# A change to a kernel

A Trainium2 kernel in raw Bass. Each change is traced through the code before it is run; then its result is given, and at the end why.

## The inputs

From the reference program:

~~~python
kernel_name = 'mk_seq_postln_d1_jaxref_r4_5f6fe2'
~~~

The reference program's inputs, by name, type and shape:

~~~text
L0_attn_x: float32 [2, 2048, 256]
L0_attn_Wq: float32 [256, 1024]
L0_attn_Wk: float32 [256, 1024]
L0_attn_Wv: float32 [256, 1024]
L0_attn_Wproj: float32 [1024, 256]
L0_attn_q_rms_w: float32 [64]
L0_attn_k_rms_w: float32 [64]
L0_attn_omega: float32 [16]
L0_attn_u: float32 [16, 64]
L0_ffn_w1_w: float32 [1024, 256]
L0_ffn_w1_s: float32 [1024]
L0_ffn_w2_w: float32 [1024, 256]
L0_ffn_w2_s: float32 [1024]
L0_ffn_h1_w: float32 [1024, 1024]
L0_ffn_h1_s: float32 [1024]
L0_ffn_h2_w: float32 [1024, 1024]
L0_ffn_h2_s: float32 [1024]
L0_ffn_w3_w: float32 [256, 1024]
L0_ffn_w3_s: float32 [256]
~~~

## The kernel

This version passes the check below. Parts that the changes do not touch are left out, as marked.

~~~python
import concourse.bass as bass
from concourse import mybir
from contextlib import ExitStack
F32 = mybir.dt.float32
F32R = mybir.dt.float32r
I32 = mybir.dt.int32
ACT = mybir.ActivationFunctionType
ALU = mybir.AluOpType
AX = mybir.AxisListType
B, T, C = 2, 2048, 256
H, D = 16, 64
HID = 1024
P = 128
TT = T // P
KC = C // P
QB = 512
NQB = T // QB
TQ = QB // P
# ... lines 19 to 21 left out
CV = CB + 2
WCOLS = CV + 2 * D
NBIAS = 4
R_BIAS, R_SHIFT = D, 96
VCOLS = D + 2
HEADS = B * H
PAIRS = HEADS // 2
UNITS = [(qb, kt) for qb in range(NQB) for kt in range(TQ * (qb + 1))]
# ... lines 30 to 35 stand in the diff
HT = TT // 2
NXT = TT // 2
NTURN = NQB
SQ = 32
# ... lines 40 to 44 left out
def maxes_to(qb):
    return sum(1 for qt, _ in MAXES if qt // TQ <= qb)
def mode_of(v):
    qb, kt = UNITS[v]
    if kt - TQ * qb >= TQ // 2:
        return "F"
    return "F" if kt < TQ * qb and kt % TQ == TQ - 1 else "P"
MODES = [mode_of(v) for v in range(NU)]
# ... lines 53 to 58 stand in the diff
        extra.append((when, len(extra), step))
    for j in range(NXT):
        if j < 2:
            at(-9.5 + 0.01 * j, "x in", 0, j)
        at(-9.0 + 0.01 * j, "x", 0, j)
        at(H - 2.50 + 0.07 * j, "x in", 1, j)
        at(H - 2.38 + 0.07 * j, "x", 1, j)
    for p in range(PAIRS):
# ... lines 67 to 81 left out
        for s in range(2):
            n = 2 * p + s
            first = t0 - 0.66 if s == 0 else t0 + 0.015
# ... lines 85 to 88 left out
            for i, when in enumerate(turns):
                at(when, "turn", n, i)
            start, end = (turns[0] + 0.13, t0 + 0.24) if s == 0 else (t0 + 0.27, t0 + 1.08)
            for v, (qt, kc) in enumerate(MAXES):
                qb = qt // TQ
                when = max(start + (end - start) * v / (NM - 1), turns[qb] + 0.13)
                at(when, "max", n, v)
# ... lines 96 to 101 stand in the diff
        while extra and extra[0][0] <= until:
            step = extra.pop(0)[2]
            steps.append(step)
# ... lines 105 to 107 left out
    length = [min(TQ, TQ * (qb + 1) - kt) for qb, kt in UNITS]
    for u in range(HEADS * NU + LAG_LO):
# ... lines 110 to 126 left out
        last = u - LAG
        if last >= 0 and last < HEADS * NU:
            n, v = divmod(last, NU)
            qb, kt = UNITS[v]
            if kt == TQ * (qb + 1) - 1:
                steps.append(("take", n, qb))
                if qb == 0 and n:
                    steps.append(("sums", n - 1))
# ... lines 135 to 144 stand in the diff
            return ctx.enter_context(nc.sbuf_tensor(name, shape, dt))
        def pb(name):
# ... lines 147 to 164 stand in the diff
        x_rows = [sb(f"x_rows{i}", [P, 2, C]) for i in range(2)]
        k_split = [sb(f"k_split{i}", [P, T], F32R) for i in range(2)]
        k_ext = [sb(f"k_ext{i}", [P, T], F32R) for i in range(2)]
        q_ext = [sb(f"q_ext{i}", [P, T], F32R) for i in range(2)]
        q_max = [sb(f"q_max{i}", [P, T], F32R) for i in range(2)]
        q_twice = [sb(f"q_twice{i}", [P, QB], F32R) for i in range(Q_RING)]
        bias = [sb(f"bias{i}", [P, TT, NQB]) for i in range(2)]
        away = sb("away", [P, TT, NQB])
        key_no = sb("key_no", [P, TT])
# ... lines 174 to 181 stand in the diff
        gx, ge, gs, gp_sum = (sb(f"gate_{i}", [P, 2, TT]) for i in ("x", "e", "s", "sum"))
        c_all = sb("c_all", [P, 2, TT])
        bias_in = sb("bias_in", [P, 2, 2, 2, TT], F32R)
        bias_out = sb("bias_out", [P, P])
        kq_hi = [sb(f"kq_hi{i}", [P, QB], F32R) for i in range(2)]
        kq_lo = [sb(f"kq_lo{i}", [P, QB], F32R) for i in range(2)]
        maxes = sb("maxes", [P, TT, NQB])
# ... lines 189 to 207 left out
        ps_v = [pb(f"ps_v{i}") for i in range(2)]
# ... lines 209 to 226 left out
        pj_full = sem("pj_full")
        pj_raw = sem("pj_raw")
        pj_free = sem("pj_free")
        ss_done = sem("ss_done")
        root = sem("root")
# ... lines 232 to 235 left out
        v_done = sem("v_done")
        bias_done = sem("bias_done")
        tr_full = sem("tr_full")
# ... lines 239 to 253 left out
        lo_by = {"P": sem("lo_by_gp"), "D": sem("lo_by_dve")}
        pv_hi = sem("pv_hi")
        pv_lo = sem("pv_lo")
        y_done = sem("y_done")
# ... lines 258 to 264 stand in the diff
        GATE = 3 + 2 * GATE_PARTS
        ROOT = 3 + 3 * (ROOT_PARTS - 1)
        def units_before(n, qb):
# ... lines 268 to 317 left out
        def _(sp):
# ... lines 319 to 323 left out
            for step in steps:
# ... lines 325 to 369 left out
                if step[0] == "twice":
                    n, qb = step[1:]
                    s, grp = n % 2, n * NQB + qb
                    cols = slice(qb * QB, (qb + 1) * QB)
                    turned(sp, n, qb)
                    if grp >= Q_RING:
                        sp.wait_ge(st_full, units_before(*divmod(grp - Q_RING, NQB)))
                    for half_rows in (slice(0, D), slice(D, P)):
                        sp.dma_start(q_twice[grp % Q_RING][half_rows, :].bitcast(F32),
                                     q_max[s][0:D, cols].bitcast(F32)).then_inc(q_dup[grp % Q_RING], 16)
                if step[0] == "shift":
                    n, qb = step[1:]
                    grp = n * NQB + qb
                    sp.wait_ge(shifted, grp + 1)
                    for a in range(P // SQ):
                        row = q_ext[n % 2][R_SHIFT:R_SHIFT + 1, qb * QB:(qb + 1) * QB].bitcast(F32).rearrange("o (t p) -> o t p", t=TQ)
                        sp.dma_start(row[:, :, a * SQ:(a + 1) * SQ], shift_rows[grp % 2][a * SQ:a * SQ + TQ, :]).then_inc(row_in[grp % 2], 16)
                if step[0] == "take":
# ... lines 388 to 394 stand in the diff
                        sp.wait_ge(y_out_done[i], 16 * NQB // 2 * (n + 1))
                    sp.dma_start(sums[:, n % 2, :], yt_dram[n, D, :].rearrange("(p t) -> p t", p=P)).then_inc(sums_in[n % 2], 16)
                if step[0] == "sums out":
# ... lines 398 to 405 stand in the diff
            def link(ins):
                made[0] += 1
                ins.then_inc(s_cg, 1)
                gp.wait_ge(s_cg, made[0])
            link(nc.gpsimd.memset(ident[:], 0.0))
            link(nc.gpsimd.affine_select(out=ident[:], in_=ident[:], compare_op=ALU.not_equal, fill=1.0, base=0,
                                        pattern=[[-1, P]], channel_multiplier=1))
# ... lines 413 to 421 left out
            link(nc.gpsimd.affine_select(out=mask_f, in_=mask_f, compare_op=ALU.is_ge, fill=NEG,
                                        base=0, pattern=[[1, P]], channel_multiplier=-1))
            link(nc.gpsimd.affine_select(out=mask_row[:, QB - P:QB], in_=mask_row[:, QB - P:QB], compare_op=ALU.is_ge, fill=NEG,
                                        base=0, pattern=[[-1, P]], channel_multiplier=1))
# ... lines 426 to 443 left out
            for step in steps:
                if step[0] == "weights":
# ... lines 446 to 452 left out
                    for k in range(KC):
                        gp.wait_ge(w_first, KC * p + k + 1)
                        nc.gpsimd.tensor_tensor(w_lo[:, k, :], w_in[:, k, :], w_hi[:, k, :].bitcast(F32), ALU.subtract).then_inc(w_done, 1)
                if step[0] == "values in":
                    n, i = step[1:]
                    s, rows = n % 2, slice(i % 2 * HT, (i % 2 + 1) * HT)
                    v = raw[:, :, CV + s * D:CV + (s + 1) * D]
                    if i == 0:
                        gp.wait_ge(pj_free, TT * (n // 2 + 1))
                        if n >= 2:
                            gp.wait_ge(pv_hi, NU * (n - 1))
                            gp.wait_ge(pv_lo, count_of("PD", NU * (n - 1)))
                    if i < 2:
                        nc.gpsimd.tensor_tensor(v_main[s][:, rows, 0:D], v[:, rows, :], one[:, 0:1].unsqueeze(2).broadcast_to([P, HT, D]), ALU.mult).then_inc(v_hi, 1)
                    elif i < 4:
                        gp.wait_ge(v_hi, 2 * n + i - 1)
                        nc.gpsimd.tensor_tensor(v_rest[s][:, rows, 0:D], v[:, rows, :], v_main[s][:, rows, 0:D].bitcast(F32), ALU.subtract).then_inc(v_done, 1)
                    else:
                        nc.gpsimd.tensor_tensor(v_full[s][:, :, :, 0:D], v.rearrange("p (g t) d -> p g t d", t=TQ)[:, :, TQ // 2:, :],
                                                one[:, 0:1].unsqueeze(2).unsqueeze(3).broadcast_to([P, NQB, TQ // 2, D]), ALU.mult).then_inc(v_done, 1)
                if step[0] == "values":
# ... lines 474 to 479 stand in the diff
            def softplus_start():
                act.wait_ge(s_cv, 7)
                nc.scalar.activation(ge[:, 0, :], gs[:, 0, :], ACT.Exp).then_inc(s_ce, 1)
            for step in steps:
                if step[0] == "x":
# ... lines 485 to 488 left out
                    nc.scalar.activation(xt_hi[:, :, j * 2 * P:(j + 1) * 2 * P],
                                         bank[:].rearrange("p (k t) -> p k t", k=KC), ACT.Copy).then_inc(xt_first, 1)
                    if i == NXT - 1:
                        softplus_start()
                if step[0] == "project":
                    p, t = step[1:]
                    act.wait_ge(pj_full, TT * p + t + 1)
# ... lines 496 to 539 left out
        def _(dve):
# ... lines 541 to 605 left out
            for step in steps:
# ... lines 607 to 719 left out
                if step[0] == "most":
                    n, qb = step[1:]
                    dve.wait_ge(mx_free, NM * n + maxes_to(qb))
                    grp = n * NQB + qb
                    if grp >= 2:
                        dve.wait_ge(shifted, grp - 1)
                    nc.vector.tensor_reduce(neg_max[grp % 2][:, 0:TQ], maxes[:, qb * TQ:(qb + 1) * TQ, 0:qb + 1],
                                            AX.X, ALU.max, negate=True).then_inc(nm_done, 1)
                if step[0] == "shift":
                    n, qb = step[1:]
                    grp = n * NQB + qb
                    dve.wait_ge(nm_done, grp + 1)
                    if grp >= 2:
                        dve.wait_ge(row_in[grp % 2], 16 * (P // SQ) * (grp // 2))
                    nc.vector.transpose(shift_rows[grp % 2][:], neg_max[grp % 2][:].bitcast(F32)).then_inc(shifted, 1)
# ... lines 735 to 738 left out
                if step[0] == "take":
                    n, qb = step[1:]
                    grp = n * NQB + qb
                    dve.wait_ge(pv_hi, units_before(n, qb))
# ... lines 743 to 749 stand in the diff
                    nc.vector.reciprocal(sums[:, n % 2, :], sums[:, n % 2, :]).then_inc(sums_done, 1)
        @block.tensor
        def _(pe):
            pe.wait_ge(s_cg, IDENT_MADE)
            for step in steps:
                if step[0] == "x":
# ... lines 756 to 758 left out
                    if b == 0:
                        pe.wait_ge(xb_in[j // 4], 16)
                        rows = x_first[j // 4][:, j % 4, :, :]
                    else:
                        pe.wait_ge(xr_in[j % 2], 16 * (j // 2 + 1))
                        rows = x_rows[j % 2][:]
                    if b == 1 and j == 0:
                        pe.wait_ge(pj_free, TT * (PAIRS // B))
# ... lines 767 to 770 left out
                    for k in range(KC):
                        for t in range(2):
                            last = nc.tensor.transpose(bank[:, (2 * k + t) * P:(2 * k + t + 1) * P],
# ... lines 774 to 811 left out
                if step[0] == "scores":
# ... lines 813 to 830 left out
                    if diag:
                        last = nc.tensor.matmul(ps_s[u_ % 2][:, off:off + P], ident_r[:], mask_kq[:], start=False, stop=True)
                    last.then_inc(st_full, 1)
                if step[0] == "values":
# ... lines 835 to 837 left out
                    grp = n * NQB + qb
# ... lines 839 to 842 left out
                    if kt == 0 and grp >= 2:
                        pe.wait_ge(y_done, grp - 1)
                    if MODES[v] == "F":
                        pe.wait_ge(ex_done, u_ + 1)
                        nc.tensor.matmul(bank[0:VCOLS, off:QB], v_full[s][:, kt // TQ, kt % TQ - TQ // 2, :], e_all[:, u_ % E_RING, off:QB],
                                         start=False, stop=kt == TQ * (qb + 1) - 1, skip_group_check=True).then_inc(pv_hi, 1)
# ... lines 849 to 855 left out
                if step[0] == "values rest":
                    n, v = step[1:]
                    u_, s = NU * n + v, n % 2
                    qb, kt = UNITS[v]
                    off = max(0, kt - TQ * qb) * P
                    i = count_of("PD", u_)
# ... lines 862 to 872 stand in the diff
def split_sum(nc, out, pairs):
    terms = [(a, c) for (ah, al), (ch, cl) in pairs for a, c in ((ah, ch), (ah, cl), (al, ch))]
    for i, (a, c) in enumerate(terms):
        last = nc.tensor.matmul(out, a, c, start=i == 0, stop=i == len(terms) - 1)
    return last
def stage_target(item, half, table):
    hi, lo, row, narrow = table[item]
    if narrow:
# ... lines 881 to 887 stand in the diff
            return ctx.enter_context(nc.sbuf_tensor(name, shape, dt))
        def pb(name):
# ... lines 890 to 927 stand in the diff
        y_scaled = sem("up_y_scaled")
        yhi_done = sem("up_yhi_done")
# ... lines 930 to 936 stand in the diff
        ln_done = sem("up_ln_done")
        x1_out = sem("up_x1_out")
        xt_full = sem("up_xt_full")
        xt_hi = sem("up_xt_hi")
# ... lines 941 to 945 left out
        lo_done = sem("up_lo_done")
        l2_full = sem("up_l2_full")
        gelu_done = sem("up_gelu_done")
# ... lines 949 to 956 stand in the diff
        def over_blocks(eng, first_x, body):
            first_x(0)
            body(0, True, True)
# ... lines 960 to 975 stand in the diff
            for j in range(2):
                head = i * NTOK // T * H + 2 * c + j
                sp.dma_start(y_in[j * D:(j + 1) * D, m % YR, :], yt_dram[head, 0:D, tok]).then_inc(y_load[m % YR], 16)
                sp.dma_start(r_in[j * D:(j + 1) * D, m % 2, :], recip_dram[head, tok].partition_broadcast(D)).then_inc(y_load[m % YR], 16)
        def store_x1(sp, i):
            rows = x1_dram[bass.ds(i * NTOK, NTOK), :].rearrange("(t p) c -> p t c", p=P)
            sp.wait_ge(xt_full, 2 * (i + 1))
            sp.dma_start(rows, x_tok[:]).then_inc(x1_out, 16)
        def sp_body(i, more, first):
            sp = nc.sync
            if more:
                load_x(sp, i + 1)
                for c in range(OC - 1):
                    load_y(sp, i + 1, c)
            for o in range(OC):
                if more and o == 1:
                    load_y(sp, i + 1, OC - 1)
                if more and o == TURN:
                    store_x1(sp, i + 1)
                sp.wait_ge(gelu_done, 2 + OC * i + o + 1)
# ... lines 996 to 1041 stand in the diff
            for s in stored:
                act.sem_inc(s, 1)
            def weights(r):
                act.wait_ge(wt_full, r + 1)
                out = stage_target(r // 2, r % 2, table)[0]
# ... lines 1047 to 1063 stand in the diff
                    nc.scalar.activation(x_hi[:, :, 2 * e * P:2 * (e + 1) * P],
                                         ps_t[e][:].rearrange("p (k t) -> p k t", k=KC), ACT.Copy).then_inc(xt_hi, 1)
            def body(i, more, first):
                for o in range(OC):
                    if first:
                        weights(FIRST + 2 * o)
                        weights(FIRST + 2 * o + 1)
                    act.wait_ge(l1_full, OC * i + o + 1)
                    if o == 0:
                        act.wait_ge(par, 48)
                        act.wait_ge(wp_done, 2)
                    nc.scalar.activation(silu[:, o % 2, :], ps_1[o % 2][:], ACT.Silu, scale=scale[:, 0, o:o + 1]).then_inc(silu_done, 1)
                    act.wait_ge(l1_free, 2 + OC * i + o + 1)
                    nc.scalar.activation(p_hi[:, o, :], prod[:, o % 2, :], ACT.Copy).then_inc(hi_done, 1)
                    if more and o >= OC - 2:
                        split_y(i + 1, o - (OC - 2))
                for o in range(OC):
# ... lines 1081 to 1084 left out
                        turn_x(i + 1)
                    act.wait_ge(l2_full, OC * i + o + 1)
                    act.wait_ge(stored[o % AR], 1 + 16 * ((OC // AR) * i + o // AR))
                    nc.scalar.activation(gelu[:, o % AR, :], ps_h[o % 2][:], ACT.Gelu, scale=scale[:, 2, o:o + 1]).then_inc(gelu_done, 1)
# ... lines 1089 to 1096 stand in the diff
        def _(dve):
            dve.sem_inc(xt_free, 2)
            dve.sem_inc(l1_free, 2)
            dve.sem_inc(lo_done, 2)
            def weights(r):
                dve.wait_ge(wt_hi, r + 1)
                hi, lo = stage_target(r // 2, r % 2, table)
                src = ps_t[r % 2][:].rearrange("p (o k c) -> p o k c", o=2, k=2) if table[r // 2][3] \
                    else ps_t[r % 2][:].rearrange("p (k c) -> p k c", k=4)
                nc.vector.tensor_tensor(lo, src, hi.bitcast(F32), ALU.subtract).then_inc(wt_free, 1)
# ... lines 1107 to 1113 stand in the diff
                for e in range(2):
                    tok = slice(2 * e, 2 * (e + 1))
                    nc.vector.tensor_tensor(x_tok[:, tok, :], ps_1[e][:].rearrange("p (t c) -> p t c", t=2), x_tok[:, tok, :],
                                            ALU.add).then_inc(sum_done, 1)
                dve.wait_ge(sum_done, 2 * (i + 1))
                for t in range(NT):
                    last = nc.vector.bn_stats(stats[:, t, :], x_tok[:, t, :])
                last.then_inc(bn_done, 1)
                dve.wait_ge(bn_done, 2 * i + 1)
                nc.vector.memset(rs[:, 0, :], 1.0)
                for t in range(NT):
                    last = nc.vector.bn_aggr(mean_var[:, t, :], stats[:, t, :])
                last.then_inc(bn_done, 1)
# ... lines 1127 to 1129 left out
                for t in range(NT):
                    last = nc.vector.tensor_scalar(x_tok[:, t, :], x_tok[:, t, :], mean_var[:, t, 0:1], rs[:, 1, t:t + 1],
                                                   ALU.subtract, ALU.mult)
                last.then_inc(ln_done, 1)
            for k in range(2):
# ... lines 1135 to 1143 stand in the diff
                    cut = slice(2 * e * P, 2 * (e + 1) * P)
                    nc.vector.tensor_tensor(x_lo[:, :, cut], ps_t[e][:].rearrange("p (k t) -> p k t", k=KC),
                                            x_hi[:, :, cut].bitcast(F32), ALU.subtract).then_inc(xt_free, 1)
            def body(i, more, first):
                for o in range(OC):
                    if first:
# ... lines 1150 to 1153 left out
                    nc.vector.scalar_tensor_tensor(prod[:, o % 2, :], ps_2[o % 2][:], scale[:, 1, o:o + 1], silu[:, o % 2, :],
                                                   ALU.mult, ALU.mult).then_inc(l1_free, 1)
                    dve.wait_ge(hi_done, OC * i + o + 1)
                    nc.vector.tensor_tensor(p_lo[:, o, :], prod[:, o % 2, :], p_hi[:, o, :].bitcast(F32), ALU.subtract).then_inc(lo_done, 1)
                if more:
                    first_x(i + 1)
# ... lines 1160 to 1171 stand in the diff
                    pe.wait_ge(wt_free, r - 1)
                for q in range(4):
# ... lines 1174 to 1182 stand in the diff
                if c == 0:
                    pe.wait_ge(wp_done, 2)
                    pe.wait_ge(l1_free, 2 + OC * i)
                for t in range(NT):
                    out = ps_1[t // 2][:, t % 2 * C:(t % 2 + 1) * C]
                    tok = slice(t * P, (t + 1) * P)
                    for j, (y, w) in enumerate(((y_hi, wp_hi), (y_hi, wp_lo), (y_lo, wp_hi))):
                        last = nc.tensor.matmul(out, y[:, m % 2, tok], w[:, c, :], start=c == 0 and t % 2 == 0 and j == 0,
                                                stop=c == OC - 1 and j == 2, skip_group_check=True)
                last.then_inc(y_used, 1)
            def turn_x(i):
                pe.wait_ge(ln_done, i + 1)
                for e in range(2):
                    pe.wait_ge(xt_free, 2 * i + e + 1)
                    for k in range(KC):
                        for t in range(2):
                            last = nc.tensor.transpose(ps_t[e][:, (2 * k + t) * P:(2 * k + t + 1) * P],
                                                       x_tok[:, 2 * e + t, k * P:(k + 1) * P], ident[:])
                    last.then_inc(xt_full, 1)
            def body(i, more, first):
                for o in range(OC):
# ... lines 1204 to 1211 left out
                    split_sum(nc, ps_2[o % 2][:], [((w2_hi[:, k, col], w2_lo[:, k, col]), (x_hi[:, k, :], x_lo[:, k, :]))
                                                   for k in range(KC)]).then_inc(l1_full, 1)
                if first:
                    pe.wait_ge(wt_free, NW)
                for o in range(OC):
# ... lines 1217 to 1223 left out
                    for k in range(OC):
                        if o == 0:
                            pe.wait_ge(lo_done, 2 + OC * i + k + 1)
                        for j, (w, p) in enumerate(((h1_hi, p_hi), (h1_lo, p_hi), (h1_hi, p_lo))):
                            last = nc.tensor.matmul(ps_h[o % 2][:], w[:, k, col], p[:, k, :], start=k == 0 and j == 0,
                                                    stop=k == OC - 1 and j == 2)
# ... lines 1230 to 1236 stand in the diff
    ctx = ExitStack()
    with ctx:
        def sb(name, shape, dt=F32):
            return ctx.enter_context(nc.sbuf_tensor(name, shape, dt))
        def pb(name):
            return ctx.enter_context(nc.psum_tensor(name, [P, 512], F32))
        def sem(name):
            return ctx.enter_context(nc.semaphore(name))
        ident = sb("dn_ident", [P, P])
        stage = [sb(f"dn_stage{i}", [P, 8 * P]) for i in range(2)]
        h2_hi, h2_lo = sb("h2_hi", [P, OC, HID], F32R), sb("h2_lo", [P, OC, HID], F32R)
        w3_hi, w3_lo = sb("w3_hi", [P, OC, C], F32R), sb("w3_lo", [P, OC, C], F32R)
        scale = sb("dn_scale", [P, OC])
# ... lines 1250 to 1252 left out
        gelu = sb("dn_gelu", [P, 2, NTOK])
        b_hi, b_lo = sb("b_hi", [P, OC, NTOK], F32R), sb("b_lo", [P, OC, NTOK], F32R)
        x_tok = sb("dn_x", [P, NT, C])
# ... lines 1256 to 1259 left out
        power = sb("dn_power", [P, NT])
# ... lines 1261 to 1263 left out
        par = sem("dn_par")
        made = sem("dn_made")
        staged = [sem(f"dn_staged{i}") for i in range(2)]
        wt_full = sem("dn_wt_full")
        wt_hi = sem("dn_wt_hi")
        wt_free = sem("dn_wt_free")
        a_load = sem("dn_a_load")
        x_load = sem("dn_x_load")
# ... lines 1272 to 1286 left out
        rows = [(h2_w, slice(i * P, (i + 1) * P)) for i in range(OC)] + [(w3_w, slice(i * P, (i + 1) * P)) for i in range(KC)]
        NW = 2 * len(table)
        def over_blocks(eng, split_a, body):
            split_a(0)
            body(0, True, True)
            for i in range(1, NBLK - 1):
                body(i, True, False)
            body(NBLK - 1, False, False)
# ... lines 1295 to 1335 left out
            def weights(r):
                act.wait_ge(wt_full, r + 1)
                nc.scalar.activation(stage_target(r // 2, r % 2, table)[0], ps_t[r % 2][:].rearrange("p (k c) -> p k c", k=4),
                                     ACT.Copy).then_inc(wt_hi, 1)
# ... lines 1340 to 1369 left out
            def weights(r):
                dve.wait_ge(wt_hi, r + 1)
                hi, lo = stage_target(r // 2, r % 2, table)
                nc.vector.tensor_tensor(lo, ps_t[r % 2][:].rearrange("p (k c) -> p k c", k=4), hi.bitcast(F32),
                                        ALU.subtract).then_inc(wt_free, 1)
# ... lines 1375 to 1416 left out
        def _(pe):
# ... lines 1418 to 1420 left out
            def weights(r):
                pe.wait_ge(staged[(r // 2) % 2], 16 * (r // 4 + 1))
                if r >= 2:
                    pe.wait_ge(wt_free, r - 1)
                for q in range(4):
                    last = nc.tensor.transpose(ps_t[r % 2][:, q * P:(q + 1) * P],
                                               stage[(r // 2) % 2][:, (4 * (r % 2) + q) * P:(4 * (r % 2) + q + 1) * P], ident[:])
                last.then_inc(wt_full, 1)
            for r in range(2):
                weights(r)
            def body(i, more, first):
                for o in range(OC):
# ... lines 1433 to 1438 left out
                    for k in range(OC):
                        if o == 0:
                            pe.wait_ge(alo_done, 1 + OC * i + k + 1)
                        for j, (w, p) in enumerate(((h2_hi, a_hi), (h2_lo, a_hi), (h2_hi, a_lo))):
                            last = nc.tensor.matmul(ps_h[o % 2][:], w[:, k, col], p[:, k, :], start=k == 0 and j == 0,
                                                    stop=k == OC - 1 and j == 2)
                    last.then_inc(l3_full, 1)
                if first:
                    pe.wait_ge(wt_free, NW)
                for t in range(NT):
                    tok = slice(t * P, (t + 1) * P)
                    pe.wait_ge(l4_free, 2 + NT * i + t - 1)
                    for k in range(OC):
                        if t == 0:
                            pe.wait_ge(blo_done, 2 + OC * i + k + 1)
                        for j, (p, w) in enumerate(((b_hi, w3_hi), (b_hi, w3_lo), (b_lo, w3_hi))):
                            last = nc.tensor.matmul(ps_o[t % 2][:, 0:C], p[:, k, tok], w[:, k, :], start=k == 0 and j == 0,
                                                    stop=k == OC - 1 and j == 2)
                    last.then_inc(l4_full, 1)
            over_blocks(pe, lambda i: None, body)
def program(nc, a, out):
    yt = nc.dram_tensor("yt", (B * H, D + 1, T), F32, kind="Internal").ap()
    recip = nc.dram_tensor("recip_sums", (B * H, T), F32, kind="Internal").ap()
# ... lines 1462 to 1471 stand in the diff
          "L0_attn_u": (H, D), "L0_ffn_w1_w": (HID, C), "L0_ffn_w1_s": (HID,), "L0_ffn_w2_w": (HID, C),
          "L0_ffn_w2_s": (HID,), "L0_ffn_h1_w": (HID, HID), "L0_ffn_h1_s": (HID,), "L0_ffn_h2_w": (HID, HID),
          "L0_ffn_h2_s": (HID,), "L0_ffn_w3_w": (C, HID), "L0_ffn_w3_s": (C,)}
# ... lines 1475 to 1481 left out
    for name, shape in SHAPES.items():
# ... lines 1483 to 1489 left out
~~~

## The check

Each version is built for the chip and then run in the instruction-level simulator with its race detector on. The run must end, and the outputs must be finite and agree with the reference within bounds. A version can fail by a data race, a semaphore race, a deadlock, NaN or inf, wrong values, a read of memory that it has not written, or a refusal by the build. The simulator fills memory that was never written with NaN and refuses most reads of bytes that still belong to an earlier tile.

## Change 1, to the kernel above

~~~diff
--- before.py
+++ after.py
@@ -30,6 +30,12 @@
 MAXES = [(qt, kc) for qt in range(TT) for kc in range(qt // TQ + 1)]
 NU, NM = len(UNITS), len(MAXES)
 LAG, LAG_LO = 2, 4
+NTOK = 512
+NBLK = B * T // NTOK
+OC = HID // P
+NT = NTOK // P
+STAGES = 4
+STAGE = 8 * P
 IDENT_MADE = 2
 GP_CONSTANTS = 8 + H + 5 + 14
 E_RING, HI_RING, LO_RING, Q_RING = 3, 4, 3, 3
@@ -53,6 +59,38 @@
 def count_of(modes, u):
     n, v = divmod(u, NU)
     return n * sum(m in modes for m in MODES) + sum(m in modes for m in MODES[:v])
+class Kept:
+    def __init__(self, nc, ctx):
+        def sem(name):
+            return ctx.enter_context(nc.semaphore(name))
+        def room(*uses):
+            for n, use in enumerate(uses):
+                with ExitStack() as short:
+                    stack = ctx if n == len(uses) - 1 else short
+                    yield [stack.enter_context(nc.sbuf_tensor(name, shape, dt)) for name, shape, dt in use]
+        (self.ident, self.sums), = room([("ident", [P, P], F32), ("sums", [P, 2, TT], F32)])
+        stage = [(f"up_stage{i}", [P, 8 * P], F32) for i in range(STAGES)]
+        first, late, (self.xt_hi, self.xt_lo) = room(
+            [*stage, ("up_y_first", [P, OC, NTOK], F32)],
+            [("up_stages", [P, STAGES, 8 * P], F32), ("p_lo", [P, OC, NTOK], F32R)],
+            [("xt_hi", [P, KC, T], F32R), ("xt_lo", [P, KC, T], F32R)])
+        *self.stage, self.y_first = first
+        self.p_lo = late[-1]
+        (self.r_first, self.x_tok, self.r_in), (self.gelu, self.x_hi, self.x_lo), (self.raw,) = room(
+            [("up_r_first", [P, OC, NTOK], F32), ("x_tok", [P, NT, C], F32), ("r_in", [P, 2, NTOK], F32)],
+            [("gelu", [P, AR, NTOK], F32), ("x_hi", [P, KC, NTOK], F32R), ("x_lo", [P, KC, NTOK], F32R)],
+            [("raw", [P, TT, WCOLS], F32)])
+        (self.wp_in,), (self.silu, self.prod), (self.sq,) = room(
+            [("wp_in", [P, OC, C], F32)],
+            [("silu", [P, 2, NTOK], F32), ("prod", [P, 2, NTOK], F32)],
+            [("sq", [P, 2 * TQ, 4 * D], F32)])
+        (self.y_hi,), (self.y_out,) = room([("y_hi", [P, 2, NTOK], F32R)], [("y_out", [P, 2, QB], F32)])
+        self.staged = [sem(f"up_staged{i}") for i in range(STAGES)]
+        self.wp_load = sem("up_wp_load")
+        self.x_load = sem("up_x_load")
+        self.first_load = sem("up_first_load")
+        self.first_scaled = sem("up_first_scaled")
+        self.y_out_done = [sem(f"y_out_done{i}") for i in range(2)]
 def attention_steps():
     extra = []
     def at(when, *step):
@@ -96,6 +134,14 @@
                 if v + 1 == maxes_to(qb):
                     at(when + 0.001, "most", n, qb)
                     at(when + 0.002, "shift", n, qb)
+    for i in range(STAGES):
+        at(HEADS - 3.0 + 0.1 * i, "stage", i)
+    at(HEADS - 2.55, "out weights")
+    for c in range(OC):
+        at(HEADS - 2.4 + 0.1 * c, "first y", c)
+        at(HEADS - 1.4 + 0.1 * c, "first r", c)
+        at(HEADS - 0.36 + 0.03 * c, "first scale", c)
+    at(HEADS - 0.5, "first x")
     extra.sort()
     steps, done, twice, turned = [], 0, 0, set()
     def extras(until):
@@ -135,10 +181,9 @@
                 if qb == 1 and n:
                     steps.append(("sums out", n - 1))
         extras(done / sum(length))
-    steps += [("sums", HEADS - 1), ("sums out", HEADS - 1)]
     assert not extra
     return steps
-def attention(nc, x, wq, wk, wv, q_rms_w, k_rms_w, omega, u, yt_dram, recip_dram, rows_dram):
+def attention(nc, x, wq, wk, wv, q_rms_w, k_rms_w, omega, u, yt_dram, recip_dram, rows_dram, kept, w1_w, w2_w, wproj):
     ctx = ExitStack()
     with ctx:
         def sb(name, shape, dt=F32):
@@ -147,18 +192,15 @@
             return ctx.enter_context(nc.psum_tensor(name, [P, 512], F32))
         def sem(name):
             return ctx.enter_context(nc.semaphore(name))
-        ident = sb("ident", [P, P])
+        ident, raw, sq, y_out, sums = kept.ident, kept.raw, kept.sq, kept.y_out, kept.sums
         ident_r = sb("ident_r", [P, P], F32R)
         mask_kq = sb("mask_kq", [P, P], F32R)
         mask_row = sb("mask_row", [P, QB], mybir.dt.bfloat16)
-        xt_hi = sb("xt_hi", [P, KC, T], F32R)
-        xt_lo = sb("xt_lo", [P, KC, T], F32R)
+        xt_hi, xt_lo = kept.xt_hi, kept.xt_lo
         w_in = sb("w_in", [P, KC, WCOLS])
         w_hi = sb("w_hi", [P, KC, WCOLS], F32R)
         w_lo = sb("w_lo", [P, KC, WCOLS], F32R)
         wg = sb("wg", [P, KC, H])
-        raw = sb("raw", [P, TT, WCOLS])
-        sq = sb("sq", [P, 2 * TQ, 4 * D])
         v_main = [sb(f"v_main{i}", [P, TT, VCOLS], F32R) for i in range(2)]
         v_rest = [sb(f"v_rest{i}", [P, TT, VCOLS], F32R) for i in range(2)]
         v_full = [sb(f"v_full{i}", [P, NQB, TQ // 2, VCOLS]) for i in range(2)]
@@ -174,8 +216,6 @@
         e_all = sb("e_all", [P, E_RING, QB])
         e_hi = sb("e_hi", [P, HI_RING, QB], F32R)
         e_lo = sb("e_lo", [P, LO_RING, QB], F32R)
-        y_out = sb("y_out", [D + 1, 2, QB])
-        sums = sb("sums", [P, 2, TT])
         sumsq = sb("sumsq", [P, 4, TT])
         mean_sq = sb("mean_sq", [P, 4, TT])
         newton = sb("newton", [P, 4, TT])
@@ -258,7 +298,7 @@
         sums_in = [sem(f"sums_in{i}") for i in range(2)]
         sums_done = sem("sums_done")
         sums_out = [sem(f"sums_out{i}") for i in range(2)]
-        y_out_done = [sem(f"y_out_done{i}") for i in range(2)]
+        y_out_done = kept.y_out_done
         steps = attention_steps()
         works = [s for s in steps if s[0] in ("project", "turn") or s[0] == "root" and s[2] == 0 or s[0] == "x" and s[1] == 1]
         work_no = {step: i for i, step in enumerate(works)}
@@ -388,7 +428,7 @@
                     n, qb = step[1:]
                     grp = n * NQB + qb
                     sp.wait_ge(y_done, grp + 1)
-                    sp.dma_start(yt_dram[n, :, qb * QB:(qb + 1) * QB], y_out[:, grp % 2, :]).then_inc(y_out_done[grp % 2], 16)
+                    sp.dma_start(yt_dram[n, :, qb * QB:(qb + 1) * QB], y_out[0:D + 1, grp % 2, :]).then_inc(y_out_done[grp % 2], 16)
                 if step[0] == "sums":
                     n = step[1]
                     for i in range(2):
@@ -398,8 +438,32 @@
                     n = step[1]
                     sp.wait_ge(sums_done, n + 1)
                     sp.dma_start(recip_dram[n, :].rearrange("(p t) -> p t", p=P), sums[:, n % 2, :]).then_inc(sums_out[n % 2], 16)
-            for i in range(2):
-                sp.wait_ge(sums_out[i], 16 * HEADS // 2)
+                if step[0] == "stage":
+                    i = step[1]
+                    if i == 0:
+                        sp.wait_ge(pj_full, TT * PAIRS)
+                    w, cut = weight_rows(w1_w, w2_w, None)[i]
+                    sp.dma_start(kept.stage[i][:].rearrange("p (r c) -> p r c", c=C), w[cut, :].rearrange("(r p) c -> p r c", p=P)).then_inc(kept.staged[i], 16)
+                if step[0] == "out weights":
+                    sp.wait_ge(ss_done, NQB * PAIRS)
+                    sp.dma_start(kept.wp_in[:], wproj.rearrange("(k p) c -> p k c", p=P)).then_inc(kept.wp_load, 16)
+                if step[0] == "first y":
+                    c = step[1]
+                    for j in range(2):
+                        sp.dma_start(kept.y_first[j * D:(j + 1) * D, c, :], yt_dram[2 * c + j, 0:D, 0:NTOK]).then_inc(kept.first_load, 16)
+                if step[0] == "first r":
+                    c = step[1]
+                    if c == 0:
+                        sp.wait_ge(tr_full, NTURN * HEADS)
+                        sp.wait_ge(v_done, 3 * HEADS)
+                        for i in range(2):
+                            sp.wait_ge(sums_out[i], 16 * H // 2)
+                    for j in range(2):
+                        sp.dma_start(kept.r_first[j * D:(j + 1) * D, c, :], recip_dram[2 * c + j, 0:NTOK].partition_broadcast(D)).then_inc(kept.first_load, 16)
+                if step[0] == "first x":
+                    sp.dma_start(kept.x_tok[:], x[0:NTOK, :].rearrange("(t p) c -> p t c", p=P)).then_inc(kept.x_load, 16)
+            sp.wait_ge(sums_out[0], 16 * HEADS // 2)
+            sp.wait_ge(sums_out[1], 16 * (HEADS // 2 - 1))
         @block.gpsimd
         def _(gp):
             made = [0]
@@ -474,6 +538,11 @@
                     n, v = step[1:]
                     if MODES[v] == "P":
                         take_rest(gp, nc.gpsimd, n, v)
+                if step[0] == "first scale":
+                    c = step[1]
+                    if c == 0:
+                        gp.wait_ge(kept.first_load, 16 * 4 * OC)
+                    nc.gpsimd.tensor_tensor(kept.y_first[:, c, :], kept.y_first[:, c, :], kept.r_first[:, c, :], ALU.mult).then_inc(kept.first_scaled, 1)
         @block.scalar
         def _(act):
             nc.scalar.preload_act_table(ACT.Exp)
@@ -743,7 +812,7 @@
                     dve.wait_ge(pv_lo, count_of("PD", units_before(n, qb)))
                     if grp >= 2:
                         dve.wait_ge(y_out_done[grp % 2], 16 * (grp // 2))
-                    nc.vector.tensor_copy(y_out[:, grp % 2, :], ps_v[grp % 2][0:D + 1, :]).then_inc(y_done, 1)
+                    nc.vector.tensor_copy(y_out[0:D + 1, grp % 2, :], ps_v[grp % 2][0:D + 1, :]).then_inc(y_done, 1)
                 if step[0] == "sums out":
                     n = step[1]
                     dve.wait_ge(sums_in[n % 2], 16 * (n // 2 + 1))
@@ -862,11 +931,6 @@
                     rest_taken(pe, u_)
                     nc.tensor.matmul(ps_v[(n * NQB + qb) % 2][0:VCOLS, off:QB], v_main[s][:, kt, :], e_lo[:, i % LO_RING, off:QB],
                                      start=False, stop=kt - TQ * qb == TQ // 2 - 1, skip_group_check=True).then_inc(pv_lo, 1)
-NTOK = 512
-NBLK = B * T // NTOK
-OC = HID // P
-NT = NTOK // P
-STAGES = 4
 AR = 4
 YR = 3
 TURN = 6
@@ -881,7 +945,10 @@
         cut = slice((row + 2 * half) * P, (row + 2 * half + 2) * P)
         return [w[:, :, cut].rearrange("p k (o c) -> p o k c", o=2) for w in (hi, lo)]
     return [w[:, 4 * half:4 * half + 4, row * P:(row + 1) * P] for w in (hi, lo)]
-def ffn_up(nc, yt_dram, recip_dram, x, wproj, x1_dram, w1_w, w1_s, w2_w, w2_s, h1_w, h1_s, a_dram):
+def weight_rows(w1_w, w2_w, h1_w):
+    return [(w, slice(4 * i * P, 4 * (i + 1) * P)) for w in (w1_w, w2_w) for i in range(2)] \
+        + [(h1_w, slice(i * P, (i + 1) * P)) for i in range(OC)]
+def ffn_up(nc, yt_dram, recip_dram, x, x1_dram, w1_w, w1_s, w2_w, w2_s, h1_w, h1_s, a_dram, kept):
     ctx = ExitStack()
     with ctx:
         def sb(name, shape, dt=F32):
@@ -890,38 +957,30 @@
             return ctx.enter_context(nc.psum_tensor(name, [P, 512], F32))
         def sem(name):
             return ctx.enter_context(nc.semaphore(name))
-        ident = sb("up_ident", [P, P])
-        stage = [sb(f"up_stage{i}", [P, 8 * P]) for i in range(STAGES)]
+        ident, stage, x_tok = kept.ident, kept.stage, kept.x_tok
         w1_hi, w1_lo = sb("w1_hi", [P, KC, HID], F32R), sb("w1_lo", [P, KC, HID], F32R)
         w2_hi, w2_lo = sb("w2_hi", [P, KC, HID], F32R), sb("w2_lo", [P, KC, HID], F32R)
         h1_hi, h1_lo = sb("h1_hi", [P, OC, HID], F32R), sb("h1_lo", [P, OC, HID], F32R)
         scale = sb("up_scale", [P, 3, OC])
-        x_tok = sb("x_tok", [P, NT, C])
         stats = sb("up_stats", [P, NT, 6])
         mean_var = sb("up_mean_var", [P, NT, 2])
         rs = sb("up_rs", [P, 2, NT])
         power = sb("up_power", [P, NT])
-        x_hi, x_lo = sb("x_hi", [P, KC, NTOK], F32R), sb("x_lo", [P, KC, NTOK], F32R)
-        silu = sb("silu", [P, 2, NTOK])
-        prod = sb("prod", [P, 2, NTOK])
-        p_hi, p_lo = sb("p_hi", [P, OC, NTOK], F32R), sb("p_lo", [P, OC, NTOK], F32R)
-        gelu = sb("gelu", [P, AR, NTOK])
+        p_hi, p_lo = sb("p_hi", [P, OC, NTOK], F32R), kept.p_lo
         wp_hi, wp_lo = sb("wp_hi", [P, OC, C], F32R), sb("wp_lo", [P, OC, C], F32R)
         y_in = sb("y_in", [P, YR, NTOK])
-        r_in = sb("r_in", [P, 2, NTOK])
-        y_hi, y_lo = sb("y_hi", [P, 2, NTOK], F32R), sb("y_lo", [P, 2, NTOK], F32R)
-        wp_in = [t[:].rearrange("p a (k c) -> p (a k) c", c=C) for t in (silu, prod)]
+        y_hi, y_lo = kept.y_hi, sb("y_lo", [P, 2, NTOK], F32R)
+        gelu, x_hi, x_lo, r_in, silu, prod = kept.gelu, kept.x_hi, kept.x_lo, kept.r_in, kept.silu, kept.prod
+        wp_in = [kept.wp_in[:, 4 * k:4 * (k + 1), :] for k in range(2)]
         ps_t = [pb(f"up_t{i}") for i in range(2)]
         ps_1 = [pb(f"up_1{i}") for i in range(2)]
         ps_2 = [pb(f"up_2{i}") for i in range(2)]
         ps_h = [pb(f"up_h{i}") for i in range(2)]
         par = sem("up_par")
-        made = sem("up_made")
-        staged = [sem(f"up_staged{i}") for i in range(STAGES)]
+        staged, wp_load, x_load = kept.staged, kept.wp_load, kept.x_load
         wt_full = sem("up_wt_full")
         wt_hi = sem("up_wt_hi")
         wt_free = sem("up_wt_free")
-        wp_load = sem("up_wp_load")
         wp_first = sem("up_wp_first")
         wp_done = sem("up_wp_done")
         y_load = [sem(f"up_y_load{i}") for i in range(YR)]
@@ -930,7 +989,9 @@
         ylo_done = sem("up_ylo_done")
         y_used = sem("up_y_used")
         sum_done = sem("up_sum_done")
-        x_load = sem("up_x_load")
+        sums_in = sem("up_sums_in")
+        sums_done = sem("up_sums_done")
+        sums_out = sem("up_sums_out")
         bn_done = sem("up_bn_done")
         var_done = sem("up_var_done")
         rs_done = sem("up_rs_done")
@@ -949,8 +1010,7 @@
         stored = [sem(f"up_stored{i}") for i in range(AR)]
         table = [(w1_hi, w1_lo, 4 * i, True) for i in range(2)] + [(w2_hi, w2_lo, 4 * i, True) for i in range(2)] \
             + [(h1_hi, h1_lo, i, False) for i in range(OC)]
-        rows = [(w, slice(4 * i * P, 4 * (i + 1) * P)) for w in (w1_w, w2_w) for i in range(2)] \
-            + [(h1_w, slice(i * P, (i + 1) * P)) for i in range(OC)]
+        rows = weight_rows(w1_w, w2_w, h1_w)
         NW = 2 * len(table)
         FIRST = 8
         assert NW == FIRST + 2 * OC
@@ -960,16 +1020,19 @@
             for i in range(1, NBLK - 1):
                 body(i, True, False)
             body(NBLK - 1, False, False)
+        def y_scaled_in(i, c):
+            return kept.y_first[:, c, :] if i == 0 else y_in[:, (OC * (i - 1) + c) % YR, :]
         block = ctx.enter_context(nc.Block())
         def load_x(sp, i):
             rows = x[i * NTOK:(i + 1) * NTOK, :].rearrange("(t p) c -> p t c", p=P)
-            if i > 0:
-                sp.wait_ge(x1_out, 16 * i)
+            sp.wait_ge(x1_out, 16 * i)
             sp.dma_start(x_tok[:], rows).then_inc(x_load, 16)
         def load_y(sp, i, c):
-            m = OC * i + c
+            m = OC * (i - 1) + c
+            if i == NBLK // B and c == 0:
+                sp.wait_ge(sums_out, 16)
             if m >= YR:
-                sp.wait_ge(ylo_done, m + 1 - YR)
+                sp.wait_ge(ylo_done, OC + m + 1 - YR)
             if m >= 2:
                 sp.wait_ge(y_scaled, m - 1)
             tok = slice(i * NTOK % T, i * NTOK % T + NTOK)
@@ -996,46 +1059,39 @@
                 sp.dma_start(a_dram[o * P:(o + 1) * P, bass.ds(i * NTOK, NTOK)], gelu[:, o % AR, :]).then_inc(stored[o % AR], 16)
         @block.sync
         def _(sp):
-            for k in range(2):
-                sp.dma_start(wp_in[k], wproj[4 * k * P:4 * (k + 1) * P, :].rearrange("(k p) c -> p k c", p=P)).then_inc(wp_load, 16)
             for i, s in enumerate((w1_s, w2_s, h1_s)):
                 sp.dma_start(scale[:, i, :], s.rearrange("(o p) -> p o", p=P), allow_slow_non_contiguous=True).then_inc(par, 16)
-            for i, (w, cut) in enumerate(rows):
-                if i == STAGES:
-                    for c in range(YR):
-                        load_y(sp, 0, c)
-                    load_x(sp, 0)
-                if i == 2 * STAGES:
-                    for c in range(YR, OC):
-                        load_y(sp, 0, c)
-                if i >= STAGES:
-                    sp.wait_ge(wt_full, 2 * (i - STAGES + 1))
+            for i in range(2):
+                sp.wait_ge(kept.y_out_done[i], 16 * NQB // 2 * HEADS)
+            last = HEADS - 1
+            sp.dma_start(kept.sums[:, last % 2, :], yt_dram[last, D, :].rearrange("(p t) -> p t", p=P)).then_inc(sums_in, 16)
+            for i in range(STAGES, len(rows)):
+                w, cut = rows[i]
+                sp.wait_ge(wt_full, 2 * (i - STAGES + 1))
                 sp.dma_start(stage[i % STAGES][:].rearrange("p (r c) -> p r c", c=w.shape[1]),
                              w[cut, :].rearrange("(r p) c -> p r c", p=P)).then_inc(staged[i % STAGES], 16)
+                if i == 2 * STAGES - 1:
+                    sp.wait_ge(sums_done, 1)
+                    sp.dma_start(recip_dram[last, :].rearrange("(p t) -> p t", p=P), kept.sums[:, last % 2, :]).then_inc(sums_out, 16)
             over_blocks(sp, lambda i: store_x1(sp, i), sp_body)
             sp.wait_ge(x1_out, 16 * NBLK)
             for s in stored:
                 sp.wait_ge(s, 1 + 16 * (OC // AR) * NBLK)
         @block.gpsimd
         def _(gp):
-            nc.gpsimd.memset(ident[:], 0.0).then_inc(made, 1)
-            gp.wait_ge(made, 1)
-            nc.gpsimd.affine_select(out=ident[:], in_=ident[:], compare_op=ALU.not_equal, fill=1.0, base=0,
-                                    pattern=[[-1, P]], channel_multiplier=1).then_inc(made, 1)
-            nc.gpsimd.memset(power[:], -0.5).then_inc(made, 1)
-            gp.wait_ge(made, 3)
+            nc.gpsimd.memset(power[:], -0.5)
             def root(i):
                 gp.wait_ge(var_done, i + 1)
                 nc.gpsimd.tensor_tensor(rs[:, 1, :], rs[:, 0, :], power[:], ALU.pow).then_inc(rs_done, 1)
             def first_x(i):
-                for m in range(OC * i, OC * (i + 1)):
+                for m in range(OC * (i - 1), OC * i):
                     gp.wait_ge(y_load[m % YR], 64 * (m // YR + 1))
                     nc.gpsimd.tensor_tensor(y_in[:, m % YR, :], y_in[:, m % YR, :], r_in[:, m % 2, :], ALU.mult).then_inc(y_scaled, 1)
                 root(i)
             def body(i, more, first):
                 if more:
                     first_x(i + 1)
-            over_blocks(gp, first_x, body)
+            over_blocks(gp, root, body)
         @block.scalar
         def _(act):
             act.sem_inc(gelu_done, 2)
@@ -1047,17 +1103,18 @@
                 src = ps_t[r % 2][:].rearrange("p (o k c) -> p o k c", o=2, k=2) if table[r // 2][3] \
                     else ps_t[r % 2][:].rearrange("p (k c) -> p k c", k=4)
                 nc.scalar.activation(out, src, ACT.Copy).then_inc(wt_hi, 1)
-            act.wait_ge(wp_load, 32)
+            act.wait_ge(wp_load, 16)
             for k in range(2):
                 nc.scalar.activation(wp_hi[:, 4 * k:4 * (k + 1), :], wp_in[k], ACT.Copy).then_inc(wp_first, 1)
-            for r in range(FIRST):
-                weights(r)
             def split_y(i, c):
                 m = OC * i + c
-                act.wait_ge(y_scaled, m + 1)
+                if i == 0:
+                    act.wait_ge(kept.first_scaled, c + 1)
+                else:
+                    act.wait_ge(y_scaled, m + 1 - OC)
                 if m >= 2:
                     act.wait_ge(y_used, m - 1)
-                nc.scalar.activation(y_hi[:, m % 2, :], y_in[:, m % YR, :], ACT.Copy).then_inc(yhi_done, 1)
+                nc.scalar.activation(y_hi[:, m % 2, :], y_scaled_in(i, c), ACT.Copy).then_inc(yhi_done, 1)
             def turn_x(i):
                 for e in range(2):
                     act.wait_ge(xt_full, 2 * i + e + 1)
@@ -1089,8 +1146,12 @@
                 if more:
                     nc.scalar.preload_act_table(ACT.Silu)
             def first_x(i):
+                for k in range(2):
+                    act.wait_ge(kept.y_out_done[k], 16 * NQB // 2 * HEADS)
                 for c in range(OC):
                     split_y(i, c)
+                    weights(c)
+                nc.scalar.preload_act_table(ACT.Silu)
                 turn_x(i)
             over_blocks(act, first_x, body)
         @block.vector
@@ -1107,7 +1168,7 @@
             def split_y(i, c):
                 m = OC * i + c
                 dve.wait_ge(yhi_done, m + 1)
-                nc.vector.tensor_tensor(y_lo[:, m % 2, :], y_in[:, m % YR, :], y_hi[:, m % 2, :].bitcast(F32), ALU.subtract).then_inc(ylo_done, 1)
+                nc.vector.tensor_tensor(y_lo[:, m % 2, :], y_scaled_in(i, c), y_hi[:, m % 2, :].bitcast(F32), ALU.subtract).then_inc(ylo_done, 1)
             def normalise_x(i):
                 dve.wait_ge(x_load, 16 * (i + 1))
                 dve.wait_ge(y_used, OC * (i + 1))
@@ -1135,9 +1196,6 @@
                 dve.wait_ge(wp_first, k + 1)
                 nc.vector.tensor_tensor(wp_lo[:, 4 * k:4 * (k + 1), :], wp_in[k], wp_hi[:, 4 * k:4 * (k + 1), :].bitcast(F32),
                                         ALU.subtract).then_inc(wp_done, 1)
-            for r in range(FIRST):
-                weights(r)
-            dve.wait_ge(par, 48)
             def turn_x(i):
                 for e in range(2):
                     dve.wait_ge(xt_hi, 2 * i + e + 1)
@@ -1160,12 +1218,17 @@
             def first_x(i):
                 for c in range(OC):
                     split_y(i, c)
+                    if i == 0:
+                        weights(c)
                 normalise_x(i)
                 turn_x(i)
+                if i == 0:
+                    dve.wait_ge(sums_in, 16)
+                    nc.vector.reciprocal(kept.sums[:, (HEADS - 1) % 2, :], kept.sums[:, (HEADS - 1) % 2, :]).then_inc(sums_done, 1)
+                    dve.wait_ge(par, 48)
             over_blocks(dve, first_x, body)
         @block.tensor
         def _(pe):
-            pe.wait_ge(made, 2)
             def weights(r):
                 pe.wait_ge(staged[(r // 2) % STAGES], 16 * (r // 2 // STAGES + 1))
                 if r >= 2:
@@ -1174,9 +1237,6 @@
                     last = nc.tensor.transpose(ps_t[r % 2][:, q * P:(q + 1) * P],
                                                stage[(r // 2) % STAGES][:, (4 * (r % 2) + q) * P:(4 * (r % 2) + q + 1) * P], ident[:])
                 last.then_inc(wt_full, 1)
-            for r in range(FIRST):
-                weights(r)
-            pe.wait_ge(wt_free, FIRST)
             def project_y(i, c):
                 m = OC * i + c
                 pe.wait_ge(ylo_done, m + 1)
@@ -1230,7 +1290,9 @@
                     last.then_inc(l2_full, 1)
             def first_x(i):
                 for c in range(OC):
+                    weights(c)
                     project_y(i, c)
+                pe.wait_ge(wt_free, FIRST)
                 turn_x(i)
             over_blocks(pe, first_x, body)
 def ffn_down(nc, a_dram, x1_dram, h2_w, h2_s, w3_w, w3_s, out):
@@ -1462,10 +1524,12 @@
     rows = nc.dram_tensor("bias_rows", (NBIAS, 2 * TT, P // SQ, SQ), F32, kind="Internal").ap()
     x1 = nc.dram_tensor("x1", (B * T, C), F32, kind="Internal").ap()
     hidden = nc.dram_tensor("hidden", (HID, B * T), F32, kind="Internal").ap()
-    attention(nc, a["L0_attn_x"], a["L0_attn_Wq"], a["L0_attn_Wk"], a["L0_attn_Wv"], a["L0_attn_q_rms_w"], a["L0_attn_k_rms_w"],
-              a["L0_attn_omega"], a["L0_attn_u"], yt, recip, rows)
-    ffn_up(nc, yt, recip, a["L0_attn_x"], a["L0_attn_Wproj"], x1, a["L0_ffn_w1_w"], a["L0_ffn_w1_s"], a["L0_ffn_w2_w"], a["L0_ffn_w2_s"],
-           a["L0_ffn_h1_w"], a["L0_ffn_h1_s"], hidden)
+    with ExitStack() as ctx:
+        kept = Kept(nc, ctx)
+        attention(nc, a["L0_attn_x"], a["L0_attn_Wq"], a["L0_attn_Wk"], a["L0_attn_Wv"], a["L0_attn_q_rms_w"], a["L0_attn_k_rms_w"],
+                  a["L0_attn_omega"], a["L0_attn_u"], yt, recip, rows, kept, a["L0_ffn_w1_w"], a["L0_ffn_w2_w"], a["L0_attn_Wproj"])
+        ffn_up(nc, yt, recip, a["L0_attn_x"], x1, a["L0_ffn_w1_w"], a["L0_ffn_w1_s"], a["L0_ffn_w2_w"], a["L0_ffn_w2_s"],
+               a["L0_ffn_h1_w"], a["L0_ffn_h1_s"], hidden, kept)
     ffn_down(nc, hidden, x1, a["L0_ffn_h2_w"], a["L0_ffn_h2_s"], a["L0_ffn_w3_w"], a["L0_ffn_w3_s"], out)
 SHAPES = {"L0_attn_x": (B * T, C), "L0_attn_Wq": (C, H * D), "L0_attn_Wk": (C, H * D), "L0_attn_Wv": (C, H * D),
           "L0_attn_Wproj": (H * D, C), "L0_attn_q_rms_w": (D,), "L0_attn_k_rms_w": (D,), "L0_attn_omega": (H,),
~~~

### Trace

1. Hunks in order.
   - Constants move up; `STAGE` is new.
   - `Kept` lays shared SBUF regions over each other: stages, `y_first`, `p_lo` over `xt_hi`/`xt_lo`; `r_first`, `x_tok`, `r_in`, `gelu`, `x_hi`, `x_lo` over `raw`; `wp_in`, `silu`, `prod` over `sq`; `y_hi` over `y_out`. It also keeps the semaphores.
   - `attention_steps` gains "stage", "out weights", "first y", "first r", "first scale", "first x"; the last head's "sums" and "sums out" go.
   - Attention's SP and Pool programs gain those steps; the final waits change. `y_out` becomes 128 partitions, sliced `0:D + 1`.
   - `ffn_up` takes kept buffers, drops `made`, renumbers `y_in`, and interleaves `weights(c)` with block 0's projection. SP does the last head's sums there. Pool drops the ident build and the `made` waits.
   - `program` passes `kept`.

2. Does `room` overlay correctly? Each non-final use enters `short`, yields, and is freed when the generator advances; the final use goes on `ctx`. Region 1 is 4*4096 + 8*512*4 = 32768 B, then 16384 + 16384, then 2*16384: all equal. Region 2 is 16384 + 4096 + 4096 = 24576 B, then 16384 B, then `raw` at 64*WCOLS B. `CB` is left out; four 64-wide q/k groups plus 2 plus 128 give 386 columns, 24704 B, enough if `CB` is 256. Regions 3 and 4 are 8192 and 4096 B for every use. `AR` is read at call time, after its definition. No size problem shows.

3. Stages overwrite `xt_hi`, and `y_first` overwrites `xt_lo`. SP waits `pj_full, TT * PAIRS` = 256 at "stage" 0, and PE waits for `pj_full` at `TT * p + t + 1`, last 256, on the consumer side. So every projection has read xt. "first y" sorts later (29.6 against 29.0). Whether projection of pair 15 sits before 29.0 in `steps` is in left-out lines.

4. `wp_in` over `sq` waits `ss_done` 64; its increments are left out. `r_first` and `x_tok` over `raw` follow `tr_full` 128 and `v_done` 96. Values steps i = 2, 3, 4 each give one `v_done`, so 3*32 = 96, and i = 2, 3 first wait for `v_hi`. "first x" (31.5) follows on SP. The turns of head 31 start at 30.02, before "first r" at 30.6; their end is left out.

5. DRAM reads: "first y" reads heads 0 to 15. SP has already passed "sums" of those heads, which waits `y_out_done[i]` at `16 * NQB // 2 * (n + 1)`. "first r" waits `sums_out[i]` 128, eight heads a parity. Pool waits `first_load` 16*4*8 = 512, and 16 + 16 DMAs of 16 give 512. These counts meet.

6. End of attention: `sums_out[0]` 256 is heads 0, 2, ..., 30; `sums_out[1]` 240 is heads 1, ..., 29. Head 31 is done in `ffn_up`: SP waits `y_out_done` 16*4//2*32 = 1024, and 64 stores a parity make 1024. `sums_in` 16, then the DVE reciprocal, `sums_done` 1, and `sums_out` 16, which is waited before `load_y` at i = 4, where heads 16 to 31 begin. ACT waits the same 1024 before `y_hi` overwrites `y_out`.

7. Does SP's wait for `sums_done` after row 7 deadlock? DVE reaches the reciprocal after `normalise_x(0)` and `turn_x(0)`. Those need `x_load` 16 (loaded in attention), `y_used` 8, the Pool root and ACT's xt copies. PE needs r = 0 to 7 from staged slots loaded in attention. None needs rows 8 to 11, so SP goes on. Row 11 then waits `wt_full` 16, reached at PE body(0), o = 3.

8. Interleave: at c = 0, PE turns weights(0), ACT splits y and copies weights(0), DVE subtracts both, and PE projects. At c = 2, PE needs `wt_free` 1 and ACT needs `y_used` 1, both given. At c = 7, `wt_free` 6. Then `wt_free` 8 frees `ps_t` for `turn_x`. The order progresses.

9. Rings in blocks 1 and up: m = 8(i-1)+c. For m = 3, SP waits `ylo_done` 8+3+1-3 = 9, the subtraction of m = 0. `y_scaled` m-1 = 2 frees `r_in[1]`. The last, m = 55, waits `ylo_done` 61, the subtraction of m = 52. `y_load` 64 a turn matches four DMAs. ACT waits `y_scaled` m'+1-8. Consistent.

10. Overlays inside `ffn_up`. `silu` over `wp_in`: ACT waits `wp_done` 2. `prod` is written by DVE, the engine that made the last `wp_in` read, after its wait for `silu_done`, which ACT raises after its `wp_done` wait. `p_lo` over `y_first`: DVE's own split of all eight chunks is covered by its wait for `y_used` 8, which PE raises after its `ylo_done` waits, and ACT's reads precede through `yhi_done`. `x_hi` and `gelu` over `r_first`: `first_scaled` 8 was seen before. Each is ordered.

11. `ident` is now written only in attention, and PE's `made` wait is gone. Its writes were linked by `gp.wait_ge(s_cg, ...)` and consumed by PE there. Ordered.

12. The other part of that removal is `power`. Before, `memset(power)` incremented `made`, and `gp.wait_ge(made, 3)` stood before any root. Now the line is `nc.gpsimd.memset(power[:], -0.5)` with no `then_inc`. The next Pool work is `over_blocks(gp, root, body)`: `root(0)` waits `var_done, 1`, then reads `power[:]` in `tensor_tensor(rs[:, 1, :], rs[:, 0, :], power[:], ALU.pow)`.

13. Does `var_done` cover the memset? DVE reaches it from `x_load`, `y_used`, `sum_done` and `bn_done`, coming from SP, PE and DVE. The only earlier Pool contribution is `first_scaled`, incremented before the memset was issued. Pool makes no increment between memset and root, and block 0's scaling, which used to stand there, moved into attention. So no semaphore carries the memset's completion.

14. Could program order suffice? Per core the bytes are the same partitions, so Q7 order would probably save the silicon. The Trainium skill's GPSIMD Engine Reference, however, says completion gates only what waits on the instruction's semaphore and does not hold back the next Pool instruction. The code treats same-engine read-after-write as needing a wait throughout: `link` on Pool, `gp.wait_ge(v_hi, 2 * n + i - 1)`, `dve.wait_ge(nm_done, grp + 1)`, `dve.wait_ge(bn_done, 2 * i + 1)`. The suspicion stands: write and read of `power` are unordered in the semaphore graph.

15. Weighing. The counts, rings and overlays close on printed lines, except positions in left-out step times, which could at worst give a deadlock. The `power` read is present on every schedule and lacks any completion edge; values would likely still be right, so a race detector would be what stops it. The forecast is a data race on `power` between the Pool memset and the first root.

Verdict before the run: it fails with a data race (chance of passing: 36 in 100).

### Result

The version failed with a data race.

~~~text
RaceCondition: Single-core race (core 0)
READ(up_power) without proper synchronization with prior op WRITE(up_power) which is Pool instruction #1114, but this READ is only synchronized with Pool instructions through #1113.
Prior Instruction I-36752 :  PL Memset out=[dt.float32@up_power_set:[[4, 128], [1, 4]]] mode=Const constant=3204448256 
Current Instruction I-36754 :  PL TensorTensor wait:S[up_var_done]>=1 out=[dt.float32@up_rs_set+4:[[8, 128], [1, 4]]] in=[dt.float32@up_rs_set:[[8, 128], [1, 4]], dt.float32@up_power_set:[[4, 128], [1, 4]]] op=AluOpType.pow  update:S[up_rs_done]++1
~~~

## Trying a fix

Steps 12 to 14 found this fault. The message's WRITE(up_power) is Pool instruction #1114, I-36752; the READ, I-36754, waits only for up_var_done and is synchronized with Pool through #1113. A completion increment on the memset and a Pool wait before root must be supplied.

~~~diff
--- before.py
+++ after.py
@@ -978,4 +978,5 @@
         ps_h = [pb(f"up_h{i}") for i in range(2)]
         par = sem("up_par")
+        made = sem("up_made")
         staged, wp_load, x_load = kept.staged, kept.wp_load, kept.x_load
         wt_full = sem("up_wt_full")
@@ -1080,5 +1081,6 @@
         @block.gpsimd
         def _(gp):
-            nc.gpsimd.memset(power[:], -0.5)
+            nc.gpsimd.memset(power[:], -0.5).then_inc(made, 1)
+            gp.wait_ge(made, 1)
             def root(i):
                 gp.wait_ge(var_done, i + 1)
~~~

The memset is the only producer on made, so the wait for 1 completes and orders every later read of power, including the first root. It depends on no other engine and so adds no deadlock. The cost is one more semaphore, a name the kernel had before the change. The remaining risk is a later fault in the overlays or the shared DMA buffers that this race hid; the printed counts speak against one. Chance of passing: 88 in 100.

The patched version passed the check.

The run confirms the cause: with a completion increment on the memset and a Pool wait for it, the race is gone and no other fault showed in the simulator; the patched version was not run on a chip. The patch cures the fault and keeps the whole change. It gives up only Pool's freedom to reach the `var_done` wait before the memset completes. The wait on `made` could as well stand inside `root`, before the `tensor_tensor`.

## Why change 1 failed

The rule is the detector's: a Pool read of what an earlier Pool instruction wrote needs a wait that covers the write, or an explicit drain; the Trainium skill's GPSIMD Engine Reference says that completion gates what waits on the instruction's semaphore and does not hold back the next Pool instruction. Before the change, the memset's own increment and the wait for all three set-up writes ordered every later root; block 0's scaling also stood between the memset and the first root, with increments of its own.

On a chip (not run): `power` and `rs` are both `[P, ...]` operands starting at the same partition, so of `power` each Q7 core reads only what it wrote itself. The page's hazard concerns partitions that a different core wrote, and `var_done` also comes long after. Harm is unlikely.

The trace in hindsight. The forecast was right, and steps 12 and 13 decided it. Recounted and holding: 32768 B for region 1, `first_load` 512, `sums_out` 256 and 240, `y_out_done` 1024, `v_done` 96, `ylo_done` 9 and 61.

Step 3 is false in one detail: the printed wait on `pj_full` at `TT * p + t + 1` is ACT's, `act.wait_ge(pj_full, TT * p + t + 1)`, not PE's; the SP wait for 256 still covers every projection. Step 13 is too narrow in calling `first_scaled` the only earlier Pool contribution: ACT and SP also wait for `y_out_done`, which follows DVE's "take" and its `pv_lo` wait, and so the "P" rests that Pool takes in attention. Those too come before the memset, so its conclusion holds.

Step 2's `raw` size rested on a guess of `CB`; steps 3 and 4 rested on left-out lines for the last projection, the `ss_done` increments and the turn times. The patched version, which differs from the failing one only in `made`, settles those doubts for the simulator. Step 15 thought a deadlock possible from step times; the patched version shows none.

To carry over. When a change drops a semaphore shared by several set-up writes and moves the work that followed them, check for each surviving write which increment, issued on it or on a later compute instruction or drain of its engine, reaches each of its readers, even on the same Pool queue.
